# A change to a kernel

A Trainium2 kernel in raw Bass. Each change is traced through the code before it is run; then its result is given, and at the end why.

## The reference

~~~python
import numpy as np
import jax
import jax.numpy as jnp
def _softmax(x, axis=-1):
    return jax.nn.softmax(x, axis=axis)
def _gelu(x):
    return jax.nn.gelu(x, approximate=True)
def _silu(x):
    return jax.nn.silu(x)
def _sigmoid(x):
    return jax.nn.sigmoid(x)
def _layernorm(x, axis=-1, eps=1e-05):
    m = jnp.mean(x, axis=axis, keepdims=True)
    v = jnp.var(x, axis=axis, keepdims=True)
    return (x - m) / jnp.sqrt(v + eps)
def _scatter_add(tgt, idx, src, axis=0):
    return tgt.at[idx].add(src)
def _segment_sum(src, seg, n):
    return jax.ops.segment_sum(src, seg, n)
kernel_name = 'mk_adj_preln_d1_adj_r2_953be4'
def setup_inputs(seed: int=0):
    np.random.seed(seed)
    _w = jnp.asarray
    def _rec_inputs():
        import jax
        import jax.numpy as jnp
        _gk = jax.random.key(seed)
        x = -0.0005207 + 1.001 * jax.random.normal(jax.random.fold_in(_gk, 1), (8192, 128), jnp.float32)
        _a = jax.random.bernoulli(jax.random.fold_in(_gk, 2), 0.00195312, (8192, 8192))
        adj = _a.astype(jnp.int32)
        return (x, adj)
    x, adj = _rec_inputs()
    def _L0_gnn_setup():
        import jax, jax.numpy as jnp
        import numpy as np
        ALPHA = 0.2
        key = jax.random.key(seed)
        k1, k2, k3, k4 = jax.random.split(key, 4)
        N, Fin, Fout = (4096, 128, 128)
        h = jax.random.normal(k1, (N, Fin), dtype=jnp.float32)
        adj = jax.random.randint(k2, (N, N), 0, 2, dtype=jnp.int32)
        wlim = np.sqrt(6.0 / (Fin + Fout)).astype(np.float32)
        W = jax.random.uniform(k3, (Fin, Fout), dtype=jnp.float32, minval=-wlim, maxval=wlim)
        alim = np.sqrt(6.0 / (2 * Fout + 1)).astype(np.float32)
        a = jax.random.uniform(k4, (2 * Fout, 1), dtype=jnp.float32, minval=-alim, maxval=alim)
        return {'h': h, 'adj': adj, 'W': W, 'a': a}
    _L0_gnn_all = _L0_gnn_setup()
    _L0_gnn_in = {k: v for k, v in _L0_gnn_all.items() if k in ('W', 'a')}
    del _L0_gnn_all
    return {'x': x, 'adj': adj, 'L0_gnn_W': _L0_gnn_in['W'], 'L0_gnn_a': _L0_gnn_in['a']}
def reference(x, adj, L0_gnn_W, L0_gnn_a):
    import jax
    import jax.numpy as jnp
    def _L0_gnn_ref(h, adj, W, a):
        import jax, jax.numpy as jnp
        import numpy as np
        ALPHA = 0.2
        Fout = W.shape[1]
        Wh = h @ W
        a1, a2 = (a[:Fout, 0], a[Fout:, 0])
        f1 = Wh @ a1
        f2 = Wh @ a2
        e = jax.nn.leaky_relu(f1[:, None] + f2[None, :], negative_slope=ALPHA)
        e = jnp.where(adj == 0, -jnp.inf, e)
        attention = jax.nn.softmax(e, axis=1)
        h_prime = attention @ Wh
        return h_prime
    h = jnp.maximum(_layernorm(x, axis=-1), 0.0)
    x = x + _L0_gnn_ref(h, adj, L0_gnn_W, L0_gnn_a)
    return x
_drawn_inputs = setup_inputs
def setup_inputs(seed=0):
    import zlib
    import numpy as np
    out = dict(_drawn_inputs(seed))
    spreads = {}
    factors = {}
    for name, (base, spread) in spreads.items():
        noise = np.random.default_rng([zlib.crc32(name.encode()), seed]).standard_normal(out[name].shape)
        drawn = base * np.exp(spread * noise) if base else spread * noise
        out[name] = jnp.asarray(drawn.astype(out[name].dtype))
    for name, factor in factors.items():
        out[name] = (out[name] * factor).astype(out[name].dtype)
    return out
~~~

## The kernel

This version passes the check below. Parts that the changes do not touch are left out, as marked.

~~~python
from contextlib import ExitStack
import concourse.bass as bass
from concourse import mybir
ALU = mybir.AluOpType
ACT = mybir.ActivationFunctionType
AX_X = mybir.AxisListType.X
F32 = mybir.dt.float32
F16 = mybir.dt.float16
BF16 = mybir.dt.bfloat16
F8 = mybir.dt.float8e5
I32 = mybir.dt.int32
P = 128
PACK = 4
BANK = 512
CHUNK = PACK * BANK
SLOPE = 0.2
EPS = 1e-5
LOW = 2048.0
TOP = 16384.0
NEG = 3.0e38
SCORE_SCALE = 256.0
ROUND = 12288.0
HALF = 2.0 ** -11
CLAMP = 4000.0
F2_LIMIT = 15.0
SPREAD_LIMIT = 14.0
WH_LIMITS = (2.0 ** -8, 2.0 ** 6)
def gat_kernel(nc, x, adj, W, a, out):
    N, D = x.shape
    Fo = W.shape[1]
    NB = N // P
    NQ = NB // PACK
    NC = N // CHUNK
    QC = CHUNK // (P * PACK)
    GC = PACK * NC
    TMP = 4
    NX = 4
    E1 = Fo + 1
    WC = Fo + 2
    assert D == P and Fo == P and N % CHUNK == 0 and 2 * WC * 2 == WC * 4
    with ExitStack() as ctx:
        def sb(name, shape, dt):
            return ctx.enter_context(nc.sbuf_tensor(name, shape, dt))
        def ps(name, shape, dt):
            return ctx.enter_context(nc.psum_tensor(name, shape, dt))
        def sem(name):
            return ctx.enter_context(nc.semaphore(name))
        x_sb = sb("x_sb", [P, NB, D], F32)
        wh = sb("wh", [P, NB, WC], F32)
# ... lines 50 to 52 left out
        f2row = sb("f2row", [P, N], F32)
# ... lines 54 to 58 left out
        ident = sb("ident", [P, P], F32)
# ... lines 60 to 62 left out
        mean = sb("mean", [P, NB], F32)
        rstd = sb("rstd", [P, NB], F32)
        small = sb("small", [P, 4, NB], F32)
        low = sb("low", [P, 1], F32)
        norms = sb("norms", [P, 1], F32)
        lim = sb("lim", [P, 3], F32)
        glim = sb("glim", [P, 3], F32)
        gs = sb("gs", [P, 8], F32)
        flag = sb("flag", [P, 1], I32)
        f1q = sb("f1q", [P, NB], F32)
        f1c = sb("f1c", [P, 2], F32)
        us = sb("us", [P, NB], F32)
        vs = sb("vs", [P, NB], F32)
        U = sb("U", [P, NB], F32)
        V = sb("V", [P, NB], F32)
        Ul = sb("Ul", [P, NB], F32)
        Vl = sb("Vl", [P, NB], F32)
        num = sb("num", [P, 2, E1], F32)
        inv = sb("inv", [P, 2], F32)
        tmp = sb("tmp", [P, TMP, PACK, E1], F32)
# ... lines 83 to 86 left out
        acc = ps("acc", [P, 4, BANK], F32)
        stage = ps("stage", [P, 4, BANK], F32)
        s = {n: sem(n) for n in (
            "x_loaded0", "x_loaded1", "x_loaded2", "x_loaded3", "w_loaded", "a_loaded",
            "adj_loaded0", "adj_loaded1", "adj_loaded2", "adj_loaded3",
            "ident_zero", "ident_ready", "chunk_read", "rows_done", "out_stored",
            "dve_step", "act_step", "limits_ready", "limits_reduced", "flag_ready",
            "sqrt_ready", "var_ready", "rstd_ready", "xn_ready", "xn_odd_ready", "xt_ready", "ht_ready", "whp_ready", "wh_ready",
            "rowp_ready", "row_ready", "wtp_ready", "wt_ready", "wap_ready", "wx_ready",
            "factors_ready", "norms_ready", "bound_ready", "row_even", "act_masks", "exps_ready", "exparg_ready", "scaled_ready", "high_ready", "pos_ready", "neg_ready",
            "f1_ready", "transposed", "evacuated", "masks_ready", "masks_used", "sums_ready", "first_term",
            "term_ready", "g_step", "g_shift", "g_probs", "g_tp", "g_t", "g_sums")}
        adj_loaded = [s[f"adj_loaded{c}"] for c in range(NC)]
        x_loaded = [s[f"x_loaded{c}"] for c in range(NX)]
        x_dram = x.rearrange("(q p s) d -> p q (s d)", p=P, s=PACK)
        out_dram = out.rearrange("(q p s) d -> p q (s d)", p=P, s=PACK)
        adj_dram = adj.rearrange("(q p s) (c k) -> q s c p k", p=P, s=PACK, k=CHUNK)
        xq = x_sb[:].rearrange("p (q s) d -> p q (s d)", s=PACK)
        XP = NQ // NX
        htb = ht[:].rearrange("p t c -> p (t c)")[:, 0:N].rearrange("p (t k) -> p t k", k=P)
        xn = wh[:].rearrange("p t c -> p (t c)")[:, 0:N].rearrange("p (t k) -> p t k", k=P)
        squares = f2row[:, 0:P]
        stats = f2row[:, P:P + 6 * NB].rearrange("p (t k) -> p t k", k=6)
        f2q = f2row[:].rearrange("p (q k s) -> p q s k", k=P, s=PACK)
        dropv = drop[:].rearrange("p a b -> p (a b)")
        scorev = score[:].rearrange("p a b -> p (a b)")
# ... lines 113 to 119 left out
        def _(sp):
# ... lines 121 to 129 left out
            def load(q, r, c):
                sp.dma_start(adj_sb[:, c, :], adj_dram[q, r, c]).then_inc(adj_loaded[c], 16)
# ... lines 132 to 137 left out
            with sp.Fori(1, NQ) as q:
                for r in range(PACK):
# ... lines 140 to 142 left out
                    if r == 1:
                        sp.wait_ge(s["rows_done"], q * PACK)
                        sp.dma_start(out_dram[:, q - 1, :], xq[:, q - 1, :]).then_inc(s["out_stored"], 16)
            sp.wait_ge(s["rows_done"], NB)
            sp.dma_start(out_dram[:, NQ - 1, :], xq[:, NQ - 1, :]).then_inc(s["out_stored"], 16)
            sp.wait_ge(s["out_stored"], 16 * NQ)
        @block.gpsimd
        def _(pool):
            nc.gpsimd.memset(ident[:], 0.0).then_inc(s["ident_zero"], 1)
            pool.wait_ge(s["ident_zero"], 1)
            nc.gpsimd.affine_select(out=ident[:], in_=ident[:], compare_op=ALU.not_equal, fill=1.0, base=0,
                                    pattern=[[-1, P]], channel_multiplier=1).then_inc(s["ident_ready"], 1)
            for k in range(NX):
                pool.wait_ge(s["rstd_ready"], k + 1)
                for t in range(k * NB // NX + 1, (k + 1) * NB // NX, 2):
                    ins = nc.gpsimd.tensor_scalar(xn[:, t, :], x_sb[:, t, :], mean[:, t:t + 1],
                                                  rstd[:, t:t + 1], ALU.subtract, ALU.mult)
                    if t % PACK == PACK - 1:
                        ins.then_inc(s["xn_odd_ready"], 1)
            pool.wait_ge(s["limits_ready"], 1)
            pool.wait_ge(s["bound_ready"], 1)
            nc.gpsimd.partition_all_reduce(glim[:], lim[:], P,
                                           bass.bass_isa.ReduceOp.max).then_inc(s["limits_reduced"], 1)
            pool.wait_ge(s["flag_ready"], 1)
            fast = pool.value_load(flag[0:1, 0:1], min_val=0, max_val=1)
            with pool.If(fast):
                pool.wait_ge(s["factors_ready"], 1)
                for k in range(2 * NQ):
                    sl, c = slice(k // 2 * PACK, (k // 2 + 1) * PACK), (vs, us)[k % 2]
                    if k >= TMP:
                        pool.wait_ge((s["neg_ready"], s["pos_ready"])[k % 2], (k - TMP) // 2 + 1)
                    nc.gpsimd.tensor_tensor(tmp[:, k % TMP], wh[:, sl, 0:E1],
                                            c[:, sl].unsqueeze(2).to_broadcast([P, PACK, E1]),
                                            ALU.mult).then_inc(s["scaled_ready"], 1)
            with pool.Else():
                pass
        @block.tensor
        def _(pe):
            pe.wait_ge(s["ident_ready"], 1)
            pe.wait_ge(s["w_loaded"], 16)
            nc.tensor.transpose(acc[:, 0, 0:P], wx[:, 0:Fo], ident[:]).then_inc(s["wtp_ready"], 1)
            pe.wait_ge(s["wt_ready"], 1)
            pe.wait_ge(s["a_loaded"], 16)
            nc.tensor.matmul(acc[:, 1, 0:2], wt[:], a_sb[:], start=True, stop=True).then_inc(s["wap_ready"], 1)
            for q in range(NQ + 1):
                if q < NQ:
                    pe.wait_ge(s["xn_ready"], q + 1)
                    pe.wait_ge(s["xn_odd_ready"], q + 1)
                    if q >= 2:
                        pe.wait_ge(s["ht_ready"], q - 1)
                    for r in range(PACK):
                        mm = nc.tensor.transpose(stage[:, q % 2, r * P:(r + 1) * P], xn[:, q * PACK + r, :],
                                                 ident[:])
                    mm.then_inc(s["xt_ready"], 1)
                if q >= 1:
                    g = q - 1
                    if g == 0:
                        pe.wait_ge(s["wx_ready"], 1)
                    pe.wait_ge(s["ht_ready"], g + 1)
                    if g >= 2:
                        pe.wait_ge(s["wh_ready"], g - 1)
                    for r in range(PACK):
                        o = acc[:, 2 * (g % 2) + r // 2, (r % 2) * 256:(r % 2) * 256 + WC]
                        mm = nc.tensor.matmul(o, htb[:, g * PACK + r, :], wx[:], start=(r % 2 == 0),
                                              stop=(r % 2 == 1), skip_group_check=True)
                    mm.then_inc(s["whp_ready"], 1)
            def rows(done):
                for q in range(NQ):
                    if q >= 4:
                        pe.wait_ge(s["row_ready"], done + q - 3)
                    for r in range(PACK):
                        t = q * PACK + r
                        mm = nc.tensor.transpose(acc[:, q % 4, r * P:(r + 1) * P],
                                                 wh[:, t, Fo + 1:WC].to_broadcast([P, P]), ident[:])
                    mm.then_inc(s["rowp_ready"], 1)
            pe.wait_ge(s["wh_ready"], NQ)
            rows(0)
            pe.wait_ge(s["flag_ready"], 1)
            fast = pe.value_load(flag[0:1, 0:1], min_val=0, max_val=1)
            def transposes(n, b, first=False):
                pe.wait_ge(s["chunk_read"], n + 1)
                if not (first and b < 4):
                    pe.wait_ge(s["evacuated"], n - 3)
                for k in range(QC):
                    mm = nc.tensor.transpose(stage[:, b % 4, k * P:(k + 1) * P],
                                             code[:, b % 4, :].bitcast(F32)[:, k * P:(k + 1) * P], ident[:])
                mm.then_inc(s["transposed"], 1)
            def products(n, b, rb, odd, first=False):
                pe.wait_ge(s["masks_ready"], n + 1)
                if b % 2:
                    pe.wait_ge(s["act_masks"], odd)
                c, parity = b % NC, (b // NC) % 2
                if first and b == 0:
                    pe.wait_ge(s["row_ready"], NQ)
                if c == 0 and not (first and b < 2 * NC):
                    pe.wait_ge(s["rows_done"], rb - 1)
                for k in range(QC):
                    for r in range(PACK):
                        t = (c * QC + k) * PACK + r
                        w = slice((r * QC + k) * P, (r * QC + k + 1) * P)
                        if first and rb == 0 and r == 0:
                            pe.wait_ge(s["neg_ready"], c * QC + k + 1)
                            pe.wait_ge(s["pos_ready"], c * QC + k + 1)
                        st, sp_ = (c == 0 and k == 0 and r == 0), (c == NC - 1 and k == QC - 1 and r == PACK - 1)
                        nc.tensor.matmul(acc[:, 2 * parity, 0:2 * E1], mpos[:, b % 2, w], posv[:, t, :, 0:E1],
                                         start=st, stop=sp_)
                        mm = nc.tensor.matmul(acc[:, 2 * parity + 1, 0:2 * E1], mneg[:, b % 2, w],
                                              negv[:, t, :, 0:E1], start=st, stop=sp_)
                mm.then_inc(s["masks_used"], 1)
            with pe.If(fast):
                transposes(0, 0, first=True)
                for b in range(GC):
                    if b == NC - 1:
                        transposes(NC, NC, first=True)
                    products(b, b, b // NC, b // 2 + 1, first=True)
                    ahead = 1 if b < NC - 1 else 2
                    transposes(b + ahead, b + ahead, first=True)
# ... lines 260 to 262 left out
                        products(q * GC + b, b, q * PACK + b // NC, q * (GC // 2) + b // 2 + 1)
                for b in range(GC):
                    if b < GC - 2:
                        transposes((NQ - 1) * GC + b + 2, b + 2)
                    products((NQ - 1) * GC + b, b, (NQ - 1) * PACK + b // NC, (NQ - 1) * (GC // 2) + b // 2 + 1)
            with pe.Else():
                rows(NQ)
                with pe.Fori(0, NB) as t:
                    pe.wait_ge(s["g_probs"], t + 1)
                    for q in range(NQ):
                        if q >= 4:
                            pe.wait_ge(s["g_t"], t * NQ + q - 3)
                        for r in range(PACK):
                            mm = nc.tensor.transpose(stage[:, q % 4, r * P:(r + 1) * P], expoq[:, q, r, :], ident[:])
                        mm.then_inc(s["g_tp"], 1)
                        pe.wait_ge(s["g_t"], t * NQ + q + 1)
                        for r in range(PACK):
                            mm = nc.tensor.matmul(acc[:, 0, 0:Fo], probtv[:, q % 4, r * P:(r + 1) * P],
                                                  wh[:, q * PACK + r, 0:Fo], start=(q == 0 and r == 0),
                                                  stop=(q == NQ - 1 and r == PACK - 1))
                    mm.then_inc(s["g_sums"], 1)
        @block.scalar
        def _(act):
# ... lines 286 to 291 left out
            def root(k):
                sl = slice(k * NB // NX, (k + 1) * NB // NX)
                act.wait_ge(s["var_ready"], k + 1)
                nc.scalar.activation(small[:, 1, sl], small[:, 0, sl], ACT.Sqrt).then_inc(s["sqrt_ready"], 1)
            root(0)
            for q in range(NQ + 1):
                if q % XP == 0 and q // XP + 1 < NX:
                    root(q // XP + 1)
                if q < NQ:
                    act.wait_ge(s["xt_ready"], q + 1)
                    nc.scalar.activation(htb[:, q * PACK:(q + 1) * PACK, :],
                                         stage[:, q % 2, :].rearrange("p (t k) -> p t k", k=P),
                                         ACT.Relu).then_inc(s["ht_ready"], 1)
                if q >= 1:
                    g = q - 1
                    act.wait_ge(s["whp_ready"], g + 1)
                    o = wh[:, g * PACK:(g + 1) * PACK, :].rearrange("p (b r) c -> p b r c", b=2)
                    i = acc[:, 2 * (g % 2):2 * (g % 2) + 2, :].rearrange("p b (r c) -> p b r c", r=2)[:, :, :, 0:WC]
                    for b in range(2):
                        mm = nc.scalar.activation(o[:, b], i[:, b], ACT.Copy)
                    mm.then_inc(s["wh_ready"], 1)
            def rows(done, **how):
                for q in range(NQ):
                    act.wait_ge(s["rowp_ready"], done + q + 1)
                    nc.scalar.activation(f2q[:, q], acc[:, q % 4, :].rearrange("p (s k) -> p s k", k=P), ACT.Copy,
                                         **how).then_inc(s["row_ready"], 1)
            rows(0, scale=SCORE_SCALE, bias=ROUND)
            act.wait_ge(s["flag_ready"], 1)
            fast = act.value_load(flag[0:1, 0:1], min_val=0, max_val=1)
            with act.If(fast):
                act.wait_ge(s["exparg_ready"], 1)
                for k, o in enumerate((us, vs, U, V)):
                    ins = nc.scalar.activation(o[:], small[:, k, :], ACT.Exp)
                ins.then_inc(s["exps_ready"], 1)
                def high_parts(k):
                    q, parts = k // 2, (negv, posv)[k % 2]
                    act.wait_ge(s["scaled_ready"], k + 1)
                    nc.scalar.activation(parts[:, q * PACK:(q + 1) * PACK, 0, 0:E1], tmp[:, k % TMP],
                                         ACT.Copy, scale=1.0 / LOW).then_inc(s["high_ready"], 1)
                def odd_masks(n, b):
                    return (n - b) // 2 + b // 2 + 1
                turned = act.alloc_register("transposed_count")
                masked = act.alloc_register("masks_ready_count")
                def evacuate(n, b, looped=False):
                    if looped or n >= 3:
                        if b % 2:
                            act.wait_ge(s["act_masks"], odd_masks(n, b) - 1)
                    if looped:
                        act.wait_ge(s["transposed"], turned)
                        act.wait_ge(s["masks_ready"], masked)
                        act.reg_add(turned, turned, 1)
                        act.reg_add(masked, masked, 1)
                    else:
                        act.wait_ge(s["transposed"], n + 1)
                        if n >= 2:
                            act.wait_ge(s["masks_ready"], n - 1)
                    nc.scalar.activation(
                        codet[:, b % 2, :].rearrange("p (s w) -> p s w", s=PACK),
                        stage[:, b % 4, :].bitcast(F8).rearrange("p (w s) -> p s w", s=PACK),
                        ACT.Sign).then_inc(s["evacuated"], 1)
                def act_mask(n, b, first=False):
                    act.wait_ge(s["evacuated"], n + 1)
                    if not (first and b < 2):
                        act.wait_ge(s["masks_used"], n - 1)
                    nc.scalar.activation(mneg[:, b % 2, :], codet[:, b % 2, :], ACT.Relu, scale=-1.0
                                         ).then_inc(s["act_masks"], 1)
                def first_term(rb, parity, t):
                    act.wait_ge(s["masks_used"], (rb + 1) * NC)
                    nc.scalar.activation(num[:, parity, :], acc[:, 2 * parity, 0:E1], ACT.Copy,
                                         scale=U[:, bass.ds(t, 1)]).then_inc(s["first_term"], 1)
                for c in range(NC):
                    for q in range(c * QC, (c + 1) * QC):
                        if q == c * QC + QC // 2:
                            evacuate(c, c)
                        high_parts(2 * q)
                        high_parts(2 * q + 1)
                    if c % 2:
                        act_mask(c, c, first=c < 2)
                for b in range(NC, GC):
                    evacuate(b, b)
                    if b % NC == 1:
# ... lines 373 to 380 left out
                        if b % NC == 1:
                            first_term(q * PACK + b // NC - 1, (b // NC - 1) % 2, q * PACK + b // NC - 1)
                        if b % 2:
                            act_mask(q * GC + b, b)
                first_term(NB - 1, (NB - 1) % 2, NB - 1)
            with act.Else():
                rows(NQ)
                with act.Fori(0, NB) as t:
                    act.wait_ge(s["g_shift"], t + 1)
                    nc.scalar.activation(expo, expo, ACT.Exp, bias=gm[:, 1:2],
                                         accum_out=gm[:, 2:3]).then_inc(s["g_probs"], 1)
                    for q in range(NQ):
                        act.wait_ge(s["g_tp"], t * NQ + q + 1)
                        nc.scalar.activation(probtv[:, q % 4, :], stage[:, q % 4, :], ACT.Copy).then_inc(s["g_t"], 1)
        @block.vector
        def _(dve):
            steps = [0]
            def then(ins):
                steps[0] += 1
                ins.then_inc(s["dve_step"], 1)
                dve.wait_ge(s["dve_step"], steps[0])
            me, mo = stats[:, :, 1], stats[:, :, 4]
            def statistics(h):
                dve.wait_ge(x_loaded[h], 16)
                for t in range(h * NB // NX, (h + 1) * NB // NX):
                    ins = nc.vector.bn_stats(stats[:, t, :], x_sb[:, t, :])
                then(ins)
            def variance(h):
                sl = slice(h * NB // NX, (h + 1) * NB // NX)
                nc.vector.tensor_tensor(small[:, 0, sl], me[:, sl], mo[:, sl], ALU.subtract)
                nc.vector.tensor_tensor(small[:, 2, sl], stats[:, sl, 2], stats[:, sl, 5], ALU.add)
                then(nc.vector.tensor_tensor(mean[:, sl], me[:, sl], mo[:, sl], ALU.add))
                nc.vector.tensor_scalar(mean[:, sl], mean[:, sl], 0.5, None, ALU.mult)
                then(nc.vector.tensor_tensor(small[:, 1, sl], small[:, 0, sl], small[:, 0, sl], ALU.mult))
                then(nc.vector.tensor_scalar(small[:, 3, sl], small[:, 1, sl], 0.25, EPS, ALU.mult, ALU.add))
                nc.vector.scalar_tensor_tensor(out=small[:, 0, sl], in0=small[:, 2, sl], scalar=1.0 / D,
                                               in1=small[:, 3, sl], op0=ALU.mult, op1=ALU.add
                                               ).then_inc(s["var_ready"], 1)
            def normalise(h):
                sl = slice(h * NB // NX, (h + 1) * NB // NX)
                dve.wait_ge(s["sqrt_ready"], h + 1)
                then(nc.vector.reciprocal(rstd[:, sl], small[:, 1, sl]))
                then(nc.vector.tensor_tensor(small[:, 2, sl], rstd[:, sl], rstd[:, sl], ALU.mult))
                then(nc.vector.tensor_tensor(small[:, 3, sl], small[:, 2, sl], small[:, 0, sl], ALU.mult))
                then(nc.vector.tensor_scalar(small[:, 2, sl], small[:, 3, sl], -0.5, 1.5, ALU.mult, ALU.add))
                nc.vector.tensor_tensor(rstd[:, sl], rstd[:, sl], small[:, 2, sl], ALU.mult
                                        ).then_inc(s["rstd_ready"], 1)
                dve.wait_ge(s["rstd_ready"], h + 1)
                for t in range(h * NB // NX, (h + 1) * NB // NX, 2):
                    ins = nc.vector.tensor_scalar(xn[:, t, :], x_sb[:, t, :], mean[:, t:t + 1],
                                                  rstd[:, t:t + 1], ALU.subtract, ALU.mult)
                    if t % PACK == PACK - 2:
                        ins.then_inc(s["xn_ready"], 1)
            statistics(0)
            variance(0)
            statistics(1)
            variance(1)
            dve.wait_ge(s["wap_ready"], 1)
            nc.vector.tensor_copy(wx[:, Fo:WC], acc[:, 1, 0:2]).then_inc(s["wx_ready"], 1)
            for h in range(NX):
                normalise(h)
# ... lines 442 to 444 left out
            f1, f2 = wh[:, :, Fo], wh[:, :, Fo + 1]
            dve.wait_ge(s["wh_ready"], NQ)
            nc.vector.reduce_max(lim[:, 0:1], f2, AX_X)
            then(nc.vector.tensor_reduce(low[:], f2, AX_X, ALU.min))
            nc.vector.tensor_scalar(lim[:, 1:2], low[:], -1.0, None, ALU.mult).then_inc(s["limits_ready"], 1)
            then(nc.vector.tensor_scalar(f1q[:], f1, SCORE_SCALE, None, ALU.mult))
            then(nc.vector.tensor_scalar(f1q[:], f1q[:], CLAMP, -CLAMP, ALU.min, ALU.max))
# ... lines 452 to 457 left out
            then(nc.vector.tensor_scalar(gs[:, 2:3], mW, WH_LIMITS[1], gs[:, 1:2], ALU.is_le, ALU.mult))
            then(nc.vector.tensor_scalar(gs[:, 3:4], mW, WH_LIMITS[0], gs[:, 2:3], ALU.is_ge, ALU.mult))
            nc.vector.tensor_scalar(flag[:], gs[:, 3:4], gs[:, 0:1], None, ALU.mult).then_inc(s["flag_ready"], 1)
            dve.wait_ge(s["flag_ready"], 1)
            fast = dve.value_load(flag[0:1, 0:1], min_val=0, max_val=1)
            with dve.If(fast):
                nc.vector.tensor_scalar(small[:, 0, :], f2, F, None, ALU.subtract)
                then(nc.vector.tensor_scalar(Ul[:], f1, F, None, ALU.add))
                nc.vector.tensor_scalar(small[:, 1, :], small[:, 0, :], SLOPE, None, ALU.mult)
                nc.vector.tensor_scalar(small[:, 2, :], Ul[:], 0.0, 1.0 - SLOPE, ALU.min, ALU.mult)
                nc.vector.tensor_scalar(small[:, 3, :], Ul[:], 0.0, -(1.0 - SLOPE), ALU.max, ALU.mult
                                        ).then_inc(s["exparg_ready"], 1)
                dve.wait_ge(s["exparg_ready"], 1)
                then(nc.vector.memset(wh[:, :, Fo:E1], 1.0))
                then(nc.vector.tensor_scalar(gs[:, 4:5], mW, 1.0, None, ALU.max))
                then(nc.vector.reciprocal(gs[:, 5:6], gs[:, 4:5]))
                then(nc.vector.tensor_scalar(gs[:, 6:7], gs[:, 5:6], TOP * LOW, None, ALU.mult))
                dve.wait_ge(s["exps_ready"], 1)
                nc.vector.tensor_scalar(us[:], us[:], gs[:, 6:7], None, ALU.mult)
                nc.vector.tensor_scalar(vs[:], vs[:], gs[:, 6:7], None, ALU.mult).then_inc(s["factors_ready"], 1)
                nc.vector.tensor_scalar(Ul[:], U[:], 1.0 / LOW, None, ALU.mult)
                nc.vector.tensor_scalar(Vl[:], V[:], 1.0 / LOW, None, ALU.mult)
                def low_parts(q):
                    sl = slice(q * PACK, (q + 1) * PACK)
                    for k, parts, done in ((2 * q, negv, "neg_ready"), (2 * q + 1, posv, "pos_ready")):
                        dve.wait_ge(s["high_ready"], k + 1)
                        nc.vector.scalar_tensor_tensor(out=parts[:, sl, 1, 0:E1], in0=parts[:, sl, 0, 0:E1],
                                                       scalar=-LOW, in1=tmp[:, k % TMP], op0=ALU.mult,
                                                       op1=ALU.add).then_inc(s[done], 1)
                def row_chunk(c):
                    sl = slice(c * CHUNK, (c + 1) * CHUNK)
                    dve.wait_ge(s["row_ready"], (c + 1) * QC)
                    nc.vector.tensor_scalar(f2row[:, sl], f2row[:, sl], ROUND, None, ALU.subtract
                                            ).then_inc(s["row_even"], 1)
                def f1_column(t, rb):
                    nc.vector.tensor_copy(f1c[:, rb % 2:rb % 2 + 1], f1q[:, bass.ds(t, 1)]
                                          ).then_inc(s["f1_ready"], 1)
                turned = dve.alloc_register("transposed_count")
                def codes(n, b, t, first=False, last=False, final=False):
                    c, rb = b % NC, b // NC
                    dve.wait_ge(adj_loaded[c], 16 * (t + 1))
                    if first and b < NC:
                        dve.wait_ge(s["row_even"], c + 1)
                    if c == 0:
                        dve.wait_ge(s["f1_ready"], t + 1)
                    if first or last:
                        if not (first and b < 4):
                            dve.wait_ge(s["transposed"], n - 3)
                    else:
                        dve.wait_ge(s["transposed"], turned)
                        dve.reg_add(turned, turned, 1)
                    nc.vector.scalar_tensor_tensor(out=code[:, b % 4, :], in0=f2row[:, c * CHUNK:(c + 1) * CHUNK],
                                                   scalar=f1c[:, rb % 2:rb % 2 + 1], in1=adj_sb[:, c, :],
                                                   op0=ALU.add, op1=ALU.mult, saturate=False
                                                   ).then_inc(s["chunk_read"], 1)
                    if c == NC - 2 and not final:
                        f1_column(t + 1, rb + 1)
                def masks(n, b, first=False):
                    dve.wait_ge(s["evacuated"], n + 1)
                    if not first:
                        dve.wait_ge(s["masks_used"], n - 1)
                    ins = nc.vector.tensor_scalar(mpos[:, b % 2, :], codet[:, b % 2, :], 0.0, None, ALU.max)
                    if b % 2 == 0:
                        ins = nc.vector.tensor_scalar(mneg[:, b % 2, :], codet[:, b % 2, :], -1.0, 0.0,
                                                      ALU.mult, ALU.max)
                    ins.then_inc(s["masks_ready"], 1)
                def finish(step, rb, parity):
                    r, t = num[:, parity, :], rb
                    if step == 0:
                        dve.wait_ge(s["first_term"], rb + 1)
                        ins = nc.vector.scalar_tensor_tensor(out=r, in0=acc[:, 2 * parity, E1:2 * E1],
                                                             scalar=Ul[:, bass.ds(t, 1)], in1=r,
                                                             op0=ALU.mult, op1=ALU.add)
                    else:
                        dve.wait_ge(s["term_ready"], 4 * rb + step)
                    if step in (1, 2):
                        f, o = ((V, 0), (Vl, E1))[step - 1]
                        ins = nc.vector.scalar_tensor_tensor(out=r, in0=acc[:, 2 * parity + 1, o:o + E1],
                                                             scalar=f[:, bass.ds(t, 1)], in1=r,
                                                             op0=ALU.mult, op1=ALU.add)
                    if step == 3:
                        ins = nc.vector.reciprocal(inv[:, parity:parity + 1], num[:, parity, Fo:E1])
                    if step < 4:
                        ins.then_inc(s["term_ready"], 1)
                    else:
                        xt = x_sb[:, bass.ds(t, 1), :].rearrange("p o d -> p (o d)")
                        nc.vector.scalar_tensor_tensor(out=xt, in0=num[:, parity, 0:Fo],
                                                       scalar=inv[:, parity:parity + 1], in1=xt,
                                                       op0=ALU.mult, op1=ALU.add).then_inc(s["rows_done"], 1)
                def chunk(n, b, base, first=False, ahead=True, last=False, lead=3):
                    rb = b // NC
                    masks(n, b)
                    if b % NC >= 1:
                        finish(2 * (b % NC) - 2, base + rb - 1, (rb - 1) % 2)
                    if ahead:
                        codes(n + lead, b + lead, base + (b + lead) // NC, first, last, last and b + lead >= GC - NC)
                    if 1 <= b % NC <= 2:
                        finish(2 * (b % NC) - 1, base + rb - 1, (rb - 1) % 2)
                f1_column(0, 0)
                for c in range(NC):
                    row_chunk(c)
                    codes(c, c, 0, first=True)
                    for q in range(c * QC, (c + 1) * QC):
                        if q == NQ - QC // 2:
                            codes(NC, NC, 1, first=True)
                        low_parts(q)
                    masks(c, c, first=c < 2)
# ... lines 565 to 572 left out
                        chunk(q * GC + b, b, q * PACK)
                for b in range(GC):
                    chunk((NQ - 1) * GC + b, b, (NQ - 1) * PACK, ahead=b < GC - 3, last=True)
                for st in range(5):
                    finish(st, NB - 1, (NB - 1) % 2)
            with dve.Else():
                dve.wait_ge(s["row_ready"], 2 * NQ)
                GS = 3 * NC + 5
                with dve.Fori(0, NB) as t:
                    f1t = wh[:, bass.ds(t, 1), Fo:E1].rearrange("p o c -> p (o c)")
                    for c in range(NC):
                        sl = slice(c * CHUNK, (c + 1) * CHUNK)
                        dve.wait_ge(adj_loaded[c], 16 * (t + 1))
                        nc.vector.tensor_scalar(dropv, adj_sb[:, c, :], 1.0, NEG, ALU.subtract, ALU.mult
                                                ).then_inc(s["chunk_read"], 1)
                        nc.vector.tensor_scalar(scorev, f2row[:, sl], f1t, None, ALU.add).then_inc(s["g_step"], 1)
                        dve.wait_ge(s["g_step"], t * GS + 3 * c + 1)
                        nc.vector.scalar_tensor_tensor(out=scorev, in0=scorev, scalar=SLOPE, in1=scorev,
# ... lines 591 to 611 left out
_INS = ["x", "adj", "L0_gnn_W", "L0_gnn_a"]
def kernel(**inputs):
# ... lines 614 to 619 left out
    for name in _INS:
        v = _np.ascontiguousarray(inputs[name])
        arrays[f"in_{name}_dram"] = v
        args.append(nc.dram_tensor(f"in_{name}_dram", v.shape, _mybir.dt.from_np(v.dtype), kind="ExternalInput").ap())
    shape = inputs["x"].shape
    args.append(nc.dram_tensor("out_0_dram", shape, _mybir.dt.float32, kind="ExternalOutput").ap())
# ... lines 626 to 629 left out
~~~

## The check

Each version is built for the chip and then run in the instruction-level simulator with its race detector on. The run must end, and the outputs must be finite and agree with the reference within bounds. A version can fail by a data race, a semaphore race, a deadlock, NaN or inf, wrong values, a read of memory that it has not written, or a refusal by the build. The simulator fills memory that was never written with NaN and refuses most reads of bytes that still belong to an earlier tile.

## Change 1, to the kernel above

~~~diff
--- before.py
+++ after.py
@@ -71,8 +71,7 @@
         flag = sb("flag", [P, 1], I32)
         f1q = sb("f1q", [P, NB], F32)
         f1c = sb("f1c", [P, 2], F32)
-        us = sb("us", [P, NB], F32)
-        vs = sb("vs", [P, NB], F32)
+        vu = sb("vu", [P, 2, NB], F32)
         U = sb("U", [P, NB], F32)
         V = sb("V", [P, NB], F32)
         Ul = sb("Ul", [P, NB], F32)
@@ -91,7 +90,7 @@
             "adj_loaded0", "adj_loaded1", "adj_loaded2", "adj_loaded3",
             "ident_zero", "ident_ready", "chunk_read", "rows_done", "out_stored",
             "dve_step", "act_step", "limits_ready", "limits_reduced", "flag_ready",
-            "sqrt_ready", "var_ready", "rstd_ready", "xn_ready", "xn_odd_ready", "xt_ready", "ht_ready", "whp_ready", "wh_ready",
+            "sqrt_ready", "var_ready", "rstd_ready", "xn_ready", "centred", "xn_late_ready", "xt_ready", "ht_ready", "whp_ready", "wh_ready",
             "rowp_ready", "row_ready", "wtp_ready", "wt_ready", "wap_ready", "wx_ready",
             "factors_ready", "norms_ready", "bound_ready", "row_even", "act_masks", "exps_ready", "exparg_ready", "scaled_ready", "high_ready", "pos_ready", "neg_ready",
             "f1_ready", "transposed", "evacuated", "masks_ready", "masks_used", "sums_ready", "first_term",
@@ -103,6 +102,7 @@
         adj_dram = adj.rearrange("(q p s) (c k) -> q s c p k", p=P, s=PACK, k=CHUNK)
         xq = x_sb[:].rearrange("p (q s) d -> p q (s d)", s=PACK)
         XP = NQ // NX
+        XH = NB // NX // 2
         htb = ht[:].rearrange("p t c -> p (t c)")[:, 0:N].rearrange("p (t k) -> p t k", k=P)
         xn = wh[:].rearrange("p t c -> p (t c)")[:, 0:N].rearrange("p (t k) -> p t k", k=P)
         squares = f2row[:, 0:P]
@@ -153,12 +153,15 @@
             nc.gpsimd.affine_select(out=ident[:], in_=ident[:], compare_op=ALU.not_equal, fill=1.0, base=0,
                                     pattern=[[-1, P]], channel_multiplier=1).then_inc(s["ident_ready"], 1)
             for k in range(NX):
+                sl = slice((2 * k + 1) * XH, (2 * k + 2) * XH)
                 pool.wait_ge(s["rstd_ready"], k + 1)
-                for t in range(k * NB // NX + 1, (k + 1) * NB // NX, 2):
-                    ins = nc.gpsimd.tensor_scalar(xn[:, t, :], x_sb[:, t, :], mean[:, t:t + 1],
-                                                  rstd[:, t:t + 1], ALU.subtract, ALU.mult)
-                    if t % PACK == PACK - 1:
-                        ins.then_inc(s["xn_odd_ready"], 1)
+                nc.gpsimd.tensor_tensor(xn[:, sl, :], x_sb[:, sl, :],
+                                        mean[:, sl].unsqueeze(2).to_broadcast([P, XH, D]),
+                                        ALU.subtract).then_inc(s["centred"], 1)
+                pool.wait_ge(s["centred"], k + 1)
+                nc.gpsimd.tensor_tensor(xn[:, sl, :], xn[:, sl, :],
+                                        rstd[:, sl].unsqueeze(2).to_broadcast([P, XH, D]),
+                                        ALU.mult).then_inc(s["xn_late_ready"], 1)
             pool.wait_ge(s["limits_ready"], 1)
             pool.wait_ge(s["bound_ready"], 1)
             nc.gpsimd.partition_all_reduce(glim[:], lim[:], P,
@@ -167,12 +170,12 @@
             fast = pool.value_load(flag[0:1, 0:1], min_val=0, max_val=1)
             with pool.If(fast):
                 pool.wait_ge(s["factors_ready"], 1)
-                for k in range(2 * NQ):
-                    sl, c = slice(k // 2 * PACK, (k // 2 + 1) * PACK), (vs, us)[k % 2]
-                    if k >= TMP:
-                        pool.wait_ge((s["neg_ready"], s["pos_ready"])[k % 2], (k - TMP) // 2 + 1)
-                    nc.gpsimd.tensor_tensor(tmp[:, k % TMP], wh[:, sl, 0:E1],
-                                            c[:, sl].unsqueeze(2).to_broadcast([P, PACK, E1]),
+                for q in range(NQ):
+                    sl, h = slice(q * PACK, (q + 1) * PACK), q * 2 % TMP
+                    if 2 * q >= TMP:
+                        pool.wait_ge(s["pos_ready"], q - TMP // 2 + 1)
+                    nc.gpsimd.tensor_tensor(tmp[:, h:h + 2], wh[:, sl, 0:E1].unsqueeze(1).to_broadcast([P, 2, PACK, E1]),
+                                            vu[:, :, sl].unsqueeze(3).to_broadcast([P, 2, PACK, E1]),
                                             ALU.mult).then_inc(s["scaled_ready"], 1)
             with pool.Else():
                 pass
@@ -186,8 +189,10 @@
             nc.tensor.matmul(acc[:, 1, 0:2], wt[:], a_sb[:], start=True, stop=True).then_inc(s["wap_ready"], 1)
             for q in range(NQ + 1):
                 if q < NQ:
-                    pe.wait_ge(s["xn_ready"], q + 1)
-                    pe.wait_ge(s["xn_odd_ready"], q + 1)
+                    if q % XP < XP // 2:
+                        pe.wait_ge(s["xn_ready"], q // XP * (XP // 2) + q % XP + 1)
+                    else:
+                        pe.wait_ge(s["xn_late_ready"], q // XP + 1)
                     if q >= 2:
                         pe.wait_ge(s["ht_ready"], q - 1)
                     for r in range(PACK):
@@ -206,17 +211,16 @@
                         mm = nc.tensor.matmul(o, htb[:, g * PACK + r, :], wx[:], start=(r % 2 == 0),
                                               stop=(r % 2 == 1), skip_group_check=True)
                     mm.then_inc(s["whp_ready"], 1)
-            def rows(done):
-                for q in range(NQ):
-                    if q >= 4:
-                        pe.wait_ge(s["row_ready"], done + q - 3)
-                    for r in range(PACK):
-                        t = q * PACK + r
-                        mm = nc.tensor.transpose(acc[:, q % 4, r * P:(r + 1) * P],
-                                                 wh[:, t, Fo + 1:WC].to_broadcast([P, P]), ident[:])
-                    mm.then_inc(s["rowp_ready"], 1)
+            def row(q, n):
+                if n >= 4:
+                    pe.wait_ge(s["row_ready"], n - 3)
+                for r in range(PACK):
+                    mm = nc.tensor.transpose(acc[:, n % 4, r * P:(r + 1) * P],
+                                             wh[:, q * PACK + r, Fo + 1:WC].to_broadcast([P, P]), ident[:])
+                mm.then_inc(s["rowp_ready"], 1)
             pe.wait_ge(s["wh_ready"], NQ)
-            rows(0)
+            for q in range(NQ // 2):
+                row(q, q)
             pe.wait_ge(s["flag_ready"], 1)
             fast = pe.value_load(flag[0:1, 0:1], min_val=0, max_val=1)
             def transposes(n, b, first=False):
@@ -250,6 +254,8 @@
                                               negv[:, t, :, 0:E1], start=st, stop=sp_)
                 mm.then_inc(s["masks_used"], 1)
             with pe.If(fast):
+                for q in range(NQ // 2, NQ):
+                    row(q, q)
                 transposes(0, 0, first=True)
                 for b in range(GC):
                     if b == NC - 1:
@@ -266,7 +272,8 @@
                         transposes((NQ - 1) * GC + b + 2, b + 2)
                     products((NQ - 1) * GC + b, b, (NQ - 1) * PACK + b // NC, (NQ - 1) * (GC // 2) + b // 2 + 1)
             with pe.Else():
-                rows(NQ)
+                for q in range(NQ):
+                    row(q, NQ // 2 + q)
                 with pe.Fori(0, NB) as t:
                     pe.wait_ge(s["g_probs"], t + 1)
                     for q in range(NQ):
@@ -310,22 +317,22 @@
                     for b in range(2):
                         mm = nc.scalar.activation(o[:, b], i[:, b], ACT.Copy)
                     mm.then_inc(s["wh_ready"], 1)
-            def rows(done, **how):
-                for q in range(NQ):
-                    act.wait_ge(s["rowp_ready"], done + q + 1)
-                    nc.scalar.activation(f2q[:, q], acc[:, q % 4, :].rearrange("p (s k) -> p s k", k=P), ACT.Copy,
-                                         **how).then_inc(s["row_ready"], 1)
-            rows(0, scale=SCORE_SCALE, bias=ROUND)
+            def row(q, n, **how):
+                act.wait_ge(s["rowp_ready"], n + 1)
+                nc.scalar.activation(f2q[:, q], acc[:, n % 4, :].rearrange("p (s k) -> p s k", k=P), ACT.Copy,
+                                     **how).then_inc(s["row_ready"], 1)
+            for q in range(NQ // 2):
+                row(q, q, scale=SCORE_SCALE, bias=ROUND)
             act.wait_ge(s["flag_ready"], 1)
             fast = act.value_load(flag[0:1, 0:1], min_val=0, max_val=1)
             with act.If(fast):
                 act.wait_ge(s["exparg_ready"], 1)
-                for k, o in enumerate((us, vs, U, V)):
-                    ins = nc.scalar.activation(o[:], small[:, k, :], ACT.Exp)
+                for k, o in enumerate((vu[:, 1], vu[:, 0], U[:], V[:])):
+                    ins = nc.scalar.activation(o, small[:, k, :], ACT.Exp)
                 ins.then_inc(s["exps_ready"], 1)
                 def high_parts(k):
                     q, parts = k // 2, (negv, posv)[k % 2]
-                    act.wait_ge(s["scaled_ready"], k + 1)
+                    act.wait_ge(s["scaled_ready"], k // 2 + 1)
                     nc.scalar.activation(parts[:, q * PACK:(q + 1) * PACK, 0, 0:E1], tmp[:, k % TMP],
                                          ACT.Copy, scale=1.0 / LOW).then_inc(s["high_ready"], 1)
                 def odd_masks(n, b):
@@ -363,6 +370,8 @@
                     for q in range(c * QC, (c + 1) * QC):
                         if q == c * QC + QC // 2:
                             evacuate(c, c)
+                        if q < NQ // 2:
+                            row(NQ // 2 + q, NQ // 2 + q, scale=SCORE_SCALE, bias=ROUND)
                         high_parts(2 * q)
                         high_parts(2 * q + 1)
                     if c % 2:
@@ -384,7 +393,8 @@
                             act_mask(q * GC + b, b)
                 first_term(NB - 1, (NB - 1) % 2, NB - 1)
             with act.Else():
-                rows(NQ)
+                for q in range(NQ):
+                    row(q, NQ // 2 + q)
                 with act.Fori(0, NB) as t:
                     act.wait_ge(s["g_shift"], t + 1)
                     nc.scalar.activation(expo, expo, ACT.Exp, bias=gm[:, 1:2],
@@ -426,10 +436,10 @@
                 nc.vector.tensor_tensor(rstd[:, sl], rstd[:, sl], small[:, 2, sl], ALU.mult
                                         ).then_inc(s["rstd_ready"], 1)
                 dve.wait_ge(s["rstd_ready"], h + 1)
-                for t in range(h * NB // NX, (h + 1) * NB // NX, 2):
+                for t in range(2 * h * XH, (2 * h + 1) * XH):
                     ins = nc.vector.tensor_scalar(xn[:, t, :], x_sb[:, t, :], mean[:, t:t + 1],
                                                   rstd[:, t:t + 1], ALU.subtract, ALU.mult)
-                    if t % PACK == PACK - 2:
+                    if t % PACK == PACK - 1:
                         ins.then_inc(s["xn_ready"], 1)
             statistics(0)
             variance(0)
@@ -461,6 +471,14 @@
             dve.wait_ge(s["flag_ready"], 1)
             fast = dve.value_load(flag[0:1, 0:1], min_val=0, max_val=1)
             with dve.If(fast):
+                def row_chunk(c):
+                    sl = slice(c * CHUNK, (c + 1) * CHUNK)
+                    dve.wait_ge(s["row_ready"], (c + 1) * QC)
+                    nc.vector.tensor_scalar(f2row[:, sl], f2row[:, sl], ROUND, None, ALU.subtract
+                                            ).then_inc(s["row_even"], 1)
+                def f1_column(t, rb):
+                    nc.vector.tensor_copy(f1c[:, rb % 2:rb % 2 + 1], f1q[:, bass.ds(t, 1)]
+                                          ).then_inc(s["f1_ready"], 1)
                 nc.vector.tensor_scalar(small[:, 0, :], f2, F, None, ALU.subtract)
                 then(nc.vector.tensor_scalar(Ul[:], f1, F, None, ALU.add))
                 nc.vector.tensor_scalar(small[:, 1, :], small[:, 0, :], SLOPE, None, ALU.mult)
@@ -472,9 +490,10 @@
                 then(nc.vector.tensor_scalar(gs[:, 4:5], mW, 1.0, None, ALU.max))
                 then(nc.vector.reciprocal(gs[:, 5:6], gs[:, 4:5]))
                 then(nc.vector.tensor_scalar(gs[:, 6:7], gs[:, 5:6], TOP * LOW, None, ALU.mult))
+                row_chunk(0)
+                f1_column(0, 0)
                 dve.wait_ge(s["exps_ready"], 1)
-                nc.vector.tensor_scalar(us[:], us[:], gs[:, 6:7], None, ALU.mult)
-                nc.vector.tensor_scalar(vs[:], vs[:], gs[:, 6:7], None, ALU.mult).then_inc(s["factors_ready"], 1)
+                nc.vector.tensor_scalar(vu[:], vu[:], gs[:, 6:7], None, ALU.mult).then_inc(s["factors_ready"], 1)
                 nc.vector.tensor_scalar(Ul[:], U[:], 1.0 / LOW, None, ALU.mult)
                 nc.vector.tensor_scalar(Vl[:], V[:], 1.0 / LOW, None, ALU.mult)
                 def low_parts(q):
@@ -484,14 +503,6 @@
                         nc.vector.scalar_tensor_tensor(out=parts[:, sl, 1, 0:E1], in0=parts[:, sl, 0, 0:E1],
                                                        scalar=-LOW, in1=tmp[:, k % TMP], op0=ALU.mult,
                                                        op1=ALU.add).then_inc(s[done], 1)
-                def row_chunk(c):
-                    sl = slice(c * CHUNK, (c + 1) * CHUNK)
-                    dve.wait_ge(s["row_ready"], (c + 1) * QC)
-                    nc.vector.tensor_scalar(f2row[:, sl], f2row[:, sl], ROUND, None, ALU.subtract
-                                            ).then_inc(s["row_even"], 1)
-                def f1_column(t, rb):
-                    nc.vector.tensor_copy(f1c[:, rb % 2:rb % 2 + 1], f1q[:, bass.ds(t, 1)]
-                                          ).then_inc(s["f1_ready"], 1)
                 turned = dve.alloc_register("transposed_count")
                 def codes(n, b, t, first=False, last=False, final=False):
                     c, rb = b % NC, b // NC
@@ -553,9 +564,9 @@
                         codes(n + lead, b + lead, base + (b + lead) // NC, first, last, last and b + lead >= GC - NC)
                     if 1 <= b % NC <= 2:
                         finish(2 * (b % NC) - 1, base + rb - 1, (rb - 1) % 2)
-                f1_column(0, 0)
                 for c in range(NC):
-                    row_chunk(c)
+                    if c >= 1:
+                        row_chunk(c)
                     codes(c, c, 0, first=True)
                     for q in range(c * QC, (c + 1) * QC):
                         if q == NQ - QC // 2:
@@ -576,7 +587,7 @@
                 for st in range(5):
                     finish(st, NB - 1, (NB - 1) % 2)
             with dve.Else():
-                dve.wait_ge(s["row_ready"], 2 * NQ)
+                dve.wait_ge(s["row_ready"], NQ // 2 + NQ)
                 GS = 3 * NC + 5
                 with dve.Fori(0, NB) as t:
                     f1t = wh[:, bass.ds(t, 1), Fo:E1].rearrange("p o c -> p (o c)")
~~~

### Trace

**Step 1. Hunks in order.** Constants: N=8192, NB=64, NQ=16, NC=4, QC=2048/512=4, GC=16, TMP=4, NX=4, E1=129, WC=130.
- `us`, `vs` become one `vu` [P,2,NB], same bytes.
- `xn_odd_ready` goes; `centred` and `xn_late_ready` come.
- `XH` = 64/4/2 = 8.
- Pool normalises tiles (2k+1)*8..(2k+2)*8 with two broadcast `tensor_tensor` ops.
- Pool scaling fills two `tmp` slots per instruction; `scaled_ready` counts q, not k.
- PE xn waits are split between `xn_ready` and `xn_late_ready`.
- PE `rows` becomes `row(q, n)`: eight before the flag, eight at the head of `pe.If(fast)`, sixteen in Else.
- ACT rows: eight before the flag, eight inside the c loop beside `evacuate` and `high_parts`, sixteen in Else.
- ACT exps write `vu`; `high_parts` waits `k // 2 + 1`.
- DVE normalises the first eight tiles of each quarter.
- DVE `row_chunk` and `f1_column` definitions move up; `row_chunk(0)` and `f1_column(0, 0)` run before `exps_ready`.
- DVE Else waits for 8+16 rows.

**Step 2. vu.** Writers: ACT `vu[:, 1]` (old us) and `vu[:, 0]` (old vs), before `exps_ready`. DVE scales all of `vu` after that wait and increments `factors_ready`; Pool reads after it. Index 0 goes to slot h, which is the even k and `negv`; index 1 goes to `posv`. The former pairing `(vs, us)[k % 2]` is kept.

**Step 3. Pool normalisation.** Does the second op read bytes not yet written? `pool.wait_ge(s["centred"], k + 1)` stands between the two. Mean and rstd are covered by `rstd_ready` k+1, since DVE writes mean before it. Operands are all SBUF, with two free dimensions, so Pool may take them.

**Step 4. PE xn counts.** DVE for h=0 covers t=0..7 and increments at t=3 and t=7: two per quarter. q=0 waits 1, q=1 waits 2, q=4 waits 1*2+0+1=3, q=13 waits 3*2+1+1=8. Late: q=2 and q=3 wait 1, q=15 waits 4. Each matches its writer.

**Step 5. xn shares bytes with wh.** Can ACT's wh group g overwrite an xn tile not yet transposed? Group g covers flat 520g..520g+519. g=1 ends at 1039, in tile 8, which is q=2. g=14 ends at 7799, in tile 60, which is q=15. PE transposes q=g+1 ahead of the matmuls of g, and the skill says matmuls complete in program order, so `whp_ready` g+1 covers it. Pool's tile 8 is written before that transpose through `xn_late_ready`. No race here.

**Step 6. Pool tmp reuse.** q=0 fills slots 0,1; q=1 fills 2,3; q=2 waits `pos_ready` 1, which is low_parts(0), and neg(0) precedes it on DVE. ACT's high parts of q=0 came before through `high_ready`. q=15 waits 14. The APs are partition plus three free dimensions. `high_parts(k)` waits k//2+1: k=31 waits 16, and sixteen increments exist. Consistent.

**Step 7. Rows before the flag.** PE row n writes bank n%4 and for n>=4 waits `row_ready` n-3; n=7 waits 4. ACT does rows 0..7 in a plain loop, so `row_ready` reaches 8. Both then wait for the flag, and DVE computes it from wh, needing no rows in the printed lines (some lines of that part are left out). No trouble to this point.

**Step 8. Rows after the flag, fast arm.** PE order: rows 8..15, then `transposes(0, 0, first=True)`. Waits: n=8 needs 5, n=11 needs 8, n=12 needs 9, n=13 needs 10, n=14 needs 11, n=15 needs 12.

ACT order in the c=0 trip, q=0..3:
- q=0: row(8), `row_ready`=9, then high parts 0,1.
- q=1: row(9), `row_ready`=10, then high parts 2,3.
- q=2: `if q == c * QC + QC // 2: evacuate(c, c)` is true (0+2), and it stands above the row call. So evacuate(0,0) comes before row(10).

Question: can evacuate(0,0) proceed? With n=0 it takes the non-looped branch: `act.wait_ge(s["transposed"], n + 1)`, i.e. transposed >= 1. The only increment is `mm.then_inc(s["transposed"], 1)` in `transposes`, and PE reaches its first one only after row 15.

PE: rows 12 and 13 pass with 9 and 10. Row 14 executes `pe.wait_ge(s["row_ready"], n - 3)`, needing 11. `row_ready` is incremented only in ACT's `row`, and stands at 10. The eleventh is row(10), after evacuate(0,0) in ACT's stream. PE waits for ACT and ACT waits for PE: a cycle. No other engine increments either semaphore.

**Step 9. Was this order safe before?** Formerly all sixteen rows were drained by ACT before the flag, so evacuate(0,0) never preceded a row. The four banks of `acc` let PE run only four rows ahead; evacuate after ten rows lets PE finish rows through 13, two short of sixteen. The count is exact and independent of timing.

**Step 10. Is the fast arm taken?** Limits are 15 for f2, 14 for the spread and 2^-8 to 2^6 for mW. With normalised relu rows and W, a of spread about 0.09, Wh is about 0.7 in size and f2 spans a few units, well inside. The arm should be taken; the lines that compute gs[:, 0:2] are partly left out. The Else arm runs its rows in matching order (PE n=8..23, ACT the same) and would not stall there.

**Step 11. DVE moves.** `row_chunk(0)` waits `row_ready` 4, already reached before the flag, and writes f2row columns 0..2047, while later ACT rows write columns 4096 on. `f1_column(0, 0)` still issues once, before codes. No earlier fault arises.

**Step 12. Weighing.** The sharing of wh by xn, the tmp reuse and the counts hold. The certain fault is step 8: PE at row 14 (row_ready 10 of 11) against ACT at evacuate(0,0) (transposed 0 of 1). It holds on every schedule of the fast arm, and no data race is found ahead of it. The forecast is a hang.

Verdict before the run: it deadlocks (chance of passing: 2 in 100).

### Result

The version deadlocked.

~~~text
DeadlockException: Deadlock detected!
simulate(): machine quiescent with 60 timeline(s) still parked — deadlock:
  core 0 I-286: parked on SemWait { wait: SyncWait { sync_type: semaphore, id: 145, ant_name: Some("pos_ready"), wait_mode: sem_ge_imm, wait_value: Some(3), wait_reg: None }, receive_overhead_ns: 35 }
  core 0 I-3028: parked on SemWait { wait: SyncWait { sync_type: semaphore, id: 148, ant_name: Some("transposed"), wait_mode: sem_ge_imm, wait_value: Some(1), wait_reg: None }, receive_overhead_ns: 8 }
[cut]
~~~

## Trying a fix

Step 8 found it: `transposed` 1 is ACT's evacuate(0, 0); `pos_ready` 3 is Pool at q=4, starved behind it. The printed message is cut before PE. ACT needs `row_ready` 12 before evacuate(0, 0), and 16 before evacuate(1, 1), because products(0) waits for NQ. Two rows per trip supply both.

~~~diff
--- before.py
+++ after.py
@@ -371,6 +371,6 @@
                         if q == c * QC + QC // 2:
                             evacuate(c, c)
-                        if q < NQ // 2:
-                            row(NQ // 2 + q, NQ // 2 + q, scale=SCORE_SCALE, bias=ROUND)
+                        for n in range(NQ // 2 + 2 * q, min(NQ // 2 + 2 * q + 2, NQ)):
+                            row(n, n, scale=SCORE_SCALE, bias=ROUND)
                         high_parts(2 * q)
                         high_parts(2 * q + 1)
~~~

Trips 0 and 1 drain rows 8 to 11, so `row_ready` is 12 and PE can issue row 15 and then `transposes(0, 0)`. Trips 2 and 3 drain rows 12 to 15, so products(0) finds 16 before evacuate(1, 1) needs the second transpose. Each row is still drained once, with no new buffer. The remaining risk is a race or a wrong value in code that the deadlock kept from running, including the left-out loop lines. Chance of passing: 90 in 100.

The patched version passed the check.

The run confirms that both waits are met on the fast arm in the simulator; the patched version was not run on a chip, and the Else arm was not exercised. The patch cures the fault: all eight rows stay after the flag. It gives up some spreading, with two rows in each of four trips instead of one in each of eight. Its first margin is exact: PE's row 15 needs `row_ready` 12, and ACT has drained exactly 12 rows before `evacuate(0, 0)`.

## Why change 1 failed

The deciding rule comes from the code: each engine runs its own stream in order, and two waits that each stand ahead of the increment the other needs can never be met. Before the change ACT drained all sixteen rows ahead of the flag, so no evacuation stood in front of a row.

The same rule applies a second time, at `evacuate(1, 1)`, where the change left rows 14 and 15 still to drain; no run stopped there.

A chip would hang too: the Trainium skill's page "Debugging Trainium Hangs" names an unsatisfiable set of semaphore waits as a cause of hangs.

The trace in hindsight. The forecast was right. Step 8 decided it, and step 9 holds on what protected the order before.

Step 10 estimated the input spread and partly rested on left-out lines for `gs`. The message settles it: the `pos_ready` wait stands inside `pool.If(fast)`, so the fast arm was taken. Step 7 also leaned on left-out lines for the flag; Pool's arrival at q=4 shows that the flag was computed.

The patched version keeps the changes of steps 2 to 6, so its pass agrees with their closing in the simulator. The trace stopped at the first cycle and did not count the rows ahead of `evacuate(1, 1)`, the second place where a repair has to hold.

To carry over. When a drain loop is interleaved with other waits on one engine, count the producer's drained items at each such wait and compare them with what the peer needs to reach the matching increment, including the peer's buffer depth (here four banks).
